# A change to a kernel

A Trainium2 kernel in Tile. Each change is traced through the code before it is run; then its result is given, and at the end why.

## The inputs

From the reference program:

~~~python
kernel_name = 'mk_adj_resnorm_d2_adj_512_871908'
def setup_inputs(seed: int = 0):
    np.random.seed(seed)
    _w = jnp.asarray
    def _rec_inputs():
        import jax
        import jax.numpy as jnp
        _gk = jax.random.key(seed)
        x = -0.001547 + 1.001 * jax.random.normal(jax.random.fold_in(_gk, 1), (128, 128, 512), jnp.float32)
        _a = jax.random.bernoulli(jax.random.fold_in(_gk, 2), 0.0625, (128, 128))
        _a = jnp.logical_or(_a, jnp.swapaxes(_a, -1, -2))
        _a = jnp.logical_or(_a, jnp.eye(128, dtype=bool))
        _af = _a.astype(jnp.float32)
        _af = _af * jax.random.uniform(jax.random.fold_in(_gk, 3), (128, 128), jnp.float32, 0.05, 0.237401)
        adj = _af
        return x, adj
    x, adj = _rec_inputs()
    def _L0_gnn_setup():
        import jax, jax.numpy as jnp
        import numpy as np
        key = jax.random.key(seed)
        k1, k2, k3, k4 = jax.random.split(key, 4)
        B, D, N = (4, 128, 512)
        scale = 1.0 / np.sqrt(2 * D)
        x = jax.random.normal(k1, (B, D, N), dtype=jnp.float32)
        W1 = jax.random.normal(k2, (D, D), dtype=jnp.float32) * scale
        W2 = jax.random.normal(k3, (D, D), dtype=jnp.float32) * scale
        b = jax.random.normal(k4, (D,), dtype=jnp.float32) * scale
        return {'x': x, 'W1': W1, 'W2': W2, 'b': b}
    _L0_gnn_all = _L0_gnn_setup()
    _L0_gnn_in = {k: v for k, v in _L0_gnn_all.items() if k in ('b', )}
    del _L0_gnn_all
    def _L1_gnn_setup():
        import jax, jax.numpy as jnp
        import numpy as np
        B, N, D, H = (16, 1025, 512, 8)
        LN_EPS = 1e-05
        def _make_mask(key, n):
            n_proto = n - 1
            adj = jax.random.bernoulli(key, 0.03, (n_proto, n_proto)).astype(jnp.float32)
            adj = jnp.clip(adj + adj.T + jnp.eye(n_proto, dtype=jnp.float32), 0.0, 1.0)
            mask = jnp.zeros((n, n), dtype=jnp.float32)
            mask = mask.at[0, :].set(1.0).at[:, 0].set(1.0)
            mask = mask.at[1:, 1:].set(adj)
            return mask
        key = jax.random.key(seed)
        ks = jax.random.split(key, 7)
        s = 1.0 / np.sqrt(D)
        return {'x': jax.random.normal(ks[0], (B, N, D), dtype=jnp.float32), 'w_qkv': jax.random.uniform(ks[1], (D, 3 * D), dtype=jnp.float32, minval=-s, maxval=s), 'w_proj': jax.random.uniform(ks[2], (D, D), dtype=jnp.float32, minval=-s, maxval=s), 'b_proj': jnp.zeros((D,), dtype=jnp.float32), 'ln_gamma': jnp.ones((D,), dtype=jnp.float32), 'ln_beta': jnp.zeros((D,), dtype=jnp.float32), 'attn_mask': _make_mask(ks[3], N)}
    _L1_gnn_all = _L1_gnn_setup()
    _L1_gnn_in = {k: v for k, v in _L1_gnn_all.items() if k in ('w_qkv', 'w_proj', 'b_proj', 'ln_gamma', 'ln_beta', )}
    del _L1_gnn_all
    return {
        "x": x,
        "adj": adj,
        "L0_gnn_b": _L0_gnn_in["b"],
        "L1_gnn_w_qkv": _L1_gnn_in["w_qkv"],
        "L1_gnn_w_proj": _L1_gnn_in["w_proj"],
        "L1_gnn_b_proj": _L1_gnn_in["b_proj"],
        "L1_gnn_ln_gamma": _L1_gnn_in["ln_gamma"],
        "L1_gnn_ln_beta": _L1_gnn_in["ln_beta"],
    }
~~~

## The kernel

This version passes the check below.

~~~python
from contextlib import ExitStack
import concourse.bass as bass
import concourse.tile as tile
from concourse import mybir
from concourse.masks import make_identity
from concourse._compat import with_exitstack
FP = mybir.dt.float32
AF = mybir.ActivationFunctionType
ALU = mybir.AluOpType
AX = mybir.AxisListType
H = 8
EPS = 1e-5
MASKED = -1e30
ORDER = ("p1", "p7", "p5", "p6", "p2", "p4", "p3")
B11, T1, B21, B22, T2, T3, T4 = range(7)
RIGHT = {"p1": B11, "p2": B21, "p3": B22, "p4": T4, "p5": T1, "p6": T2, "p7": T3}
BANK = {"p1": "a", "p2": "a", "p7": "c", "p4": "c", "p5": "d", "p3": "d", "p6": "b"}
@with_exitstack
def tile_adj_resnorm_d2(
    ctx: ExitStack,
    tc: tile.TileContext,
    x: bass.AP,
    adj: bass.AP,
    b0: bass.AP,
    w_qkv: bass.AP,
    w_proj: bass.AP,
    b_proj: bass.AP,
    ln_gamma: bass.AP,
    ln_beta: bass.AP,
    out: bass.AP,
):
    nc = tc.nc
    B, T, D = x.shape
    P = 128
    G = 4
    assert T == P and D == 512 and B % G == 0
    NG = B // G
    KC = D // P
    HD = D // H
    HP = H // 2
    scale = HD ** -0.5
    HT = 2 * P
    const = ctx.enter_context(tc.tile_pool(name="const", bufs=1))
    xpool = ctx.enter_context(tc.tile_pool(name="xpool", bufs=17))
    half = ctx.enter_context(tc.tile_pool(name="half", bufs=3))
    work = ctx.enter_context(tc.tile_pool(name="work", bufs=1))
    small = ctx.enter_context(tc.tile_pool(name="small", bufs=6))
    ps_b = ctx.enter_context(tc.tile_pool(name="ps_b", bufs=1, space=bass.MemoryType.PSUM))
    ps_2 = ctx.enter_context(tc.tile_pool(name="ps_2", bufs=1, space=bass.MemoryType.PSUM))
    ps_1 = ctx.enter_context(tc.tile_pool(name="ps_1", bufs=2, space=bass.MemoryType.PSUM))
    xt = {}
    def load_x(b):
        xt[b] = xpool.tile([P, D], FP, tag="xt", name=f"xt_{b}")
        nc.sync.dma_start(xt[b], x[b])
    adj_sb = const.tile([P, P], FP, name="adj_sb")
    b0_sb = const.tile([P, 1], FP, name="b0_sb")
    ident = const.tile([P, P], FP, name="ident")
    make_identity(nc, ident)
    mhalf = const.tile([P, 1], FP, name="mhalf")
    nc.vector.memset(mhalf, -0.5)
    W = {}
    def load_w(name, src):
        w = const.tile([P, 7, 2, HT], FP, name=f"w_{name}")
        W[name] = w
        s = src.rearrange("(h c p) (d f) -> h p d c f", p=P, c=2, d=2)
        for h in range(2):
            for d in range(2):
                nc.sync.dma_start(w[:, 2 * h + d], s[h, :, d])
    def weight_sums(name, engines, first=0):
        w = W[name]
        todo = [(T3, B22, T1), (T1, T1, B11), (T2, B22, T1), (T4, B21, T2)]
        for e, (o, i0, i1) in zip(engines, todo[first:]):
            e.tensor_tensor(w[:, o], w[:, i0], w[:, i1], op=ALU.subtract)
    def load_row(vec, name):
        t = const.tile([P, D], FP, name=name)
        nc.sync.dma_start(t, bass.AP(tensor=vec.tensor, offset=vec.offset, ap=[[0, P], [1, D]]))
        return t
    wsrc = {n: w_qkv[:, i * D : (i + 1) * D] for i, n in enumerate(("q", "k", "v"))}
    wsrc["o"] = w_proj
    nc.sync.dma_start(adj_sb, adj)
    load_x(0)
    load_x(1)
    nc.sync.dma_start(b0_sb, b0.rearrange("(p o) -> p o", o=1))
    load_x(2)
    load_x(3)
    load_w("q", wsrc["q"])
    load_w("k", wsrc["k"])
    load_x(4)
    beta_sb = load_row(ln_beta, "beta_sb")
    load_x(5)
    load_w("v", wsrc["v"])
    load_x(6)
    load_x(7)
    load_w("o", wsrc["o"])
    bproj_sb = load_row(b_proj, "bproj_sb")
    gamma_sb = load_row(ln_gamma, "gamma_sb")
    warm_ps = ps_1.tile([P, P], FP, tag="ps1", name="warm_ps")
    for _ in range(16):
        nc.tensor.transpose(warm_ps, ident, ident)
    adjT_ps = ps_1.tile([P, P], FP, tag="ps1", name="adjT_ps")
    nc.tensor.transpose(adjT_ps, adj_sb, ident)
    adjT = const.tile([P, P], FP, name="adjT")
    nc.scalar.copy(adjT, adjT_ps)
    mask = const.tile([P, P], FP, name="mask")
    mask_b = mask[:, None, :].to_broadcast([P, H, P])
    def stats(src, name):
        st = small.tile([P, 6], FP, tag="bnst", name=f"st_{name}")
        nc.vector.bn_stats(st, src)
        mv = small.tile([P, 2], FP, tag="mv", name=f"mv_{name}", bufs=8)
        nc.vector.bn_aggr(mv, st)
        return mv
    def rstd_of(mv, name):
        r = small.tile([P, 1], FP, tag="rstd", name=f"rstd_{name}", bufs=8)
        nc.gpsimd.tensor_scalar(r, mv[:, 1:2], EPS, None, op0=ALU.add)
        nc.gpsimd.tensor_tensor(r, r, mhalf, op=ALU.pow)
        return r
    norm0 = {}
    pa0 = {}
    def layer0_conv(b, ps=None):
        pa0[b] = ps_1.tile([P, D], FP, tag="ps1", name=f"pa_{b}") if ps is None else ps
        nc.tensor.matmul(pa0[b], adjT, xt[b], start=True, stop=True)
    def layer0_stats(b):
        mv = stats(xt[b], f"0_{b}")
        norm0[b] = mv, rstd_of(mv, f"0_{b}")
    def layer0_shift(b, eng=None):
        eng = eng or nc.gpsimd
        mv, rstd = norm0[b]
        r = small.tile([P, 1], FP, tag="r", name=f"r_{b}")
        nc.vector.tensor_reduce(r, pa0.pop(b), AX.X, ALU.max)
        eng.tensor_scalar(r, r, b0_sb, 0.0, op0=ALU.add, op1=ALU.max)
        m = small.tile([P, 1], FP, tag="m", name=f"m_{b}")
        eng.tensor_tensor(m, mv[:, 0:1], r, op=ALU.add)
        sh = small.tile([P, 1], FP, tag="sh", name=f"sh_{b}")
        eng.tensor_scalar(sh, r, m, rstd, op0=ALU.subtract, op1=ALU.mult)
        norm0[b] = rstd, sh
    def layer0_norm(b):
        rstd, sh = norm0.pop(b)
        nc.scalar.activation(xt[b], xt[b], AF.Identity, bias=sh, scale=rstd)
    xT = {}
    def transpose_x(b):
        h, j = b // 2, b % 2
        if h not in xT:
            xT[h] = half.tile([P, KC, HT], FP, tag="xT", name=f"xT_{h}")
        pt = ps_1.tile([P, KC, P], FP, tag="ps1", name=f"ptx_{b}")
        for c in range(KC):
            nc.tensor.transpose(pt[:, c, :], xt[b][:, c * P : (c + 1) * P], ident)
        nc.scalar.copy(xT[h][:, :, j * P : (j + 1) * P], pt)
    def add_beta(b):
        nc.gpsimd.tensor_tensor(xt[b], xt[b], beta_sb, op=ALU.add)
    lefts = {}
    def left_blocks(key, h0, h1):
        lefts[key] = {"p1": h0[:, 0:2, :], "p2": h0[:, 2:4, :], "a21": h1[:, 0:2, :], "p4": h1[:, 2:4, :]}
    def left_sums(key):
        s = lefts[key]
        def make(p, tag, i0, i1, op, bufs=1):
            s[p] = work.tile([P, 2, HT], FP, tag=tag, name=f"{tag}_{key[0]}{key[1]}", bufs=bufs)
            nc.vector.tensor_tensor(s[p], s[i0], s[i1], op=op)
        make("p7", "s3", "p1", "a21", ALU.subtract)
        make("p5", "s1", "a21", "p4", ALU.add)
        make("p6", "s2", "p5", "p1", ALU.subtract)
        make("p3", "s4", "p2", "p6", ALU.subtract, bufs=2)
    class Block:
        def __init__(self, name, w, left, transposed, dst):
            self.name, self.w, self.left, self.transposed = name, W[w], left, transposed
            self.dst = dst
            self.bank, self.t = {}, {}
        def tmp(self, n):
            self.t[n] = work.tile([P, 2, HT], FP, tag=f"b{n}", name=f"b{n}_{self.name}")
            return self.t[n]
        def multiply(self, p):
            bank, first = BANK[p], BANK[p] not in self.bank
            if first:
                self.bank[bank] = ps_b.tile([P, 2, HT], FP, tag=f"bank_{bank}", name=f"ps{bank}_{self.name}")
            ps, a, w = self.bank[bank], self.left[p], self.w[:, RIGHT[p]]
            for c in range(2):
                cs = slice(c * P, (c + 1) * P)
                for kc in range(2):
                    lhsT, rhs = (w[:, kc, cs], a[:, kc, :]) if self.transposed else (a[:, kc, cs], w[:, kc, :])
                    nc.tensor.matmul(
                        ps[:, c, :], lhsT, rhs, start=(first and c == 0 and kc == 0),
                        stop=(c == 1 and kc == 1), skip_group_check=True,
                    )
        def step(self, p):
            self.multiply(p)
            bank, t = self.bank, self.t
            add = lambda o, i0, i1: nc.vector.tensor_tensor(o, i0, i1, op=ALU.add)
            if p == "p1":
                nc.scalar.copy(self.tmp("t1"), bank["a"])
            elif p == "p7":
                nc.scalar.copy(self.tmp("t7"), bank["c"])
            elif p == "p5":
                add(self.tmp("t57"), bank["d"], t["t7"])
            elif p == "p6":
                add(self.tmp("u2"), bank["b"], t["t1"])
                add(self.dst(1, 1), t["t57"], t["u2"])
            elif p == "p2":
                nc.scalar.copy(self.dst(0, 0), bank["a"])
            elif p == "p4":
                add(self.dst(1, 0), bank["c"], t["u2"])
            elif p == "p3":
                add(self.dst(0, 1), bank["d"], t["u2"])
    qT, kT, vv, oT, oo = {}, {}, {}, {}, {}
    def qk_block(name, store, g):
        for h in (2 * g, 2 * g + 1):
            store[h] = half.tile([P, KC, HT], FP, tag="qkv", name=f"{name}T_{h}", bufs=8)
        dst = lambda t, d: store[2 * g + t][:, 2 * d : 2 * d + 2, :]
        return Block(f"{name}{g}", name, lefts["x", g], True, dst)
    def row_block(name, w, store, left, g, tag, bufs):
        for h in (2 * g, 2 * g + 1):
            store[h] = half.tile([P, 2, D], FP, tag=tag, name=f"{name}_{h}", bufs=bufs)
        dst = lambda t, d: store[2 * g + t][:, :, d * HT : (d + 1) * HT]
        return Block(f"{name}{g}", w, left, False, dst)
    E = {}
    def scores(b):
        h, j = b // 2, b % 2
        ts = slice(j * P, (j + 1) * P)
        psc = ps_2.tile([P, 2, HP, P], FP, tag="ps2", name=f"psc_{b}")
        for hp in range(HP):
            for s in range(2):
                rs = slice(s * HD, (s + 1) * HD)
                nc.tensor.matmul(psc[:, s, hp, :], qT[h][rs, hp, ts], kT[h][rs, hp, ts], start=True, stop=True)
        e = work.tile([P, H, P], FP, tag="e", name=f"e_{b}", bufs=2)
        nc.vector.scalar_tensor_tensor(
            e, psc.rearrange("p s a m -> p (s a) m"), scale, mask_b, op0=ALU.mult, op1=ALU.add,
        )
        nmax = small.tile([P, H], FP, tag="nmax", name=f"nmax_{b}", bufs=2)
        nc.vector.tensor_reduce(nmax, e, AX.X, ALU.max, negate=True)
        E[b] = e, nmax
    def exps(b):
        e, nmax = E[b]
        sums = small.tile([P, H], FP, tag="sums", name=f"sums_{b}", bufs=2)
        for j in range(H):
            nc.scalar.activation(
                e[:, j, :], e[:, j, :], AF.Exp, bias=nmax[:, j : j + 1], accum_out=sums[:, j : j + 1],
            )
        E[b] = e, sums
    def normalize(b):
        e, sums = E[b]
        rsum = small.tile([P, H], FP, tag="rsum", name=f"rsum_{b}", bufs=2)
        nc.vector.reciprocal(rsum, sums)
        nc.vector.tensor_tensor(e, e, rsum[:, :, None].to_broadcast([P, H, P]), op=ALU.mult)
    eT = {}
    def transpose_e(b):
        e, _ = E.pop(b)
        ppt = ps_2.tile([P, H, P], FP, tag="ps2", name=f"ppt_{b}")
        for j in range(H):
            nc.tensor.transpose(ppt[:, j, :], e[:, j, :], ident)
        eT[b] = work.tile([P, H, P], FP, tag="eT", name=f"eT_{b}")
        nc.scalar.copy(eT[b], ppt)
    def attend(b):
        h, j = b // 2, b % 2
        if j == 0:
            oT[h] = half.tile([P, KC, HT], FP, tag="oT", name=f"oT_{h}")
        et = eT.pop(b)
        pav = ps_1.tile([P, HP, P], FP, tag="ps1", name=f"pav_{b}")
        for hp in range(HP):
            for s in range(2):
                hd = 2 * hp + s
                nc.tensor.matmul(
                    pav[s * HD : (s + 1) * HD, hp, :], vv[h][:, j, hd * HD : (hd + 1) * HD],
                    et[:, s * HP + hp, :], start=True, stop=True,
                )
        nc.scalar.copy(oT[h][:, :, j * P : (j + 1) * P], pav)
    F = {}
    def end1(b):
        o = oo[b // 2][:, b % 2, :]
        nc.vector.tensor_tensor(o, o, bproj_sb, op=ALU.add)
        mv = stats(o, f"1_{b}")
        F[b] = mv, rstd_of(mv, f"1_{b}")
    def end2(b):
        o = oo[b // 2][:, b % 2, :]
        mv, rstd = F[b]
        t = work.tile([P, D], FP, tag="t", name=f"t_{b}", bufs=2)
        nc.vector.scalar_tensor_tensor(t, o, mv[:, 0:1], gamma_sb, op0=ALU.subtract, op1=ALU.mult)
        nc.vector.scalar_tensor_tensor(t, t, rstd, o, op0=ALU.mult, op1=ALU.add)
        y = xt[b]
        nc.vector.tensor_tensor(y, t, y, op=ALU.add)
        mv2 = stats(y, f"2_{b}")
        rstd2 = rstd_of(mv2, f"2_{b}")
        sh = small.tile([P, 1], FP, tag="sh2", name=f"sh2_{b}")
        nc.gpsimd.tensor_scalar(sh, mv2[:, 0:1], rstd2, -1.0, op0=ALU.mult, op1=ALU.mult)
        F[b] = rstd2, sh
    def end3(b):
        rstd2, sh = F.pop(b)
        y = xt.pop(b)
        nc.scalar.activation(y, y, AF.Identity, bias=sh, scale=rstd2)
        nc.sync.dma_start(out[b], y)
    wo = W["o"]
    def plain_o(b):
        raise NotImplementedError
    events = []
    def at(i, k, f, *a):
        events.append(((i, k), len(events), f, a))
    def x_sums(g):
        left_blocks(("x", g), xT[2 * g], xT[2 * g + 1])
        left_sums(("x", g))
    def o_sums(g):
        left_blocks(("o", g), oT[2 * g], oT[2 * g + 1])
        left_sums(("o", g))
    def block_at(slot, make, order=ORDER):
        box = []
        at(slot, -0.5, lambda: box.append(make()))
        for k, p in enumerate(order):
            at(slot, k, lambda p=p: box[0].step(p))
    for b in range(B):
        g, j = b // G, b % G
        at(b, 1.1, scores, b)
        at(b, 2.1, exps, b)
        at(b, 5.1, normalize, b)
        at(b + 1, 3.1, transpose_e, b)
        at(b + 1, 5.2, attend, b)
        if g >= 1:
            early = b == G
            pre = G * (g - 2) + 2 + j
            if b >= 2 * G:
                at(pre - 2, 6.1, load_x, b)
            at(pre - 1 + early, 2.2, layer0_conv, b)
            at(pre - 1 + early, 2.3, layer0_stats, b)
            at(pre - 1 + early, 2.4, layer0_shift, b)
            at(pre, 0.1 + 3 * early, layer0_norm, b)
            at(pre, 4.1, transpose_x, b)
            at(pre, 5.3, add_beta, b)
        post = G * (g + 1) + 2 + j
        at(post, 0.2, end1, b)
        at(post, 3.2, end2, b)
        at(post, 6.2, end3, b)
    for g in range(NG):
        if g >= 1:
            at(G * (g - 1) + 1, 6.3, x_sums, g)
        order = ORDER if g else ("p1", "p2", "p7", "p5", "p6", "p4", "p3")
        block_at(G * (g - 1) + 2, lambda g=g: qk_block("q", qT, g), order)
        block_at(G * (g - 1) + 3, lambda g=g: qk_block("k", kT, g))
        block_at(G * g, lambda g=g: row_block("v", "v", vv, lefts["x", g], g, "qkv", 8))
        at(G * (g + 1), 6.3, o_sums, g)
        block_at(G * (g + 1) + 1, lambda g=g: row_block("o", "o", oo, lefts["o", g], g, "o", 3))
    V, GP = nc.vector, nc.gpsimd
    for b, bank in enumerate("abcd"):
        layer0_conv(b, ps_b.tile([P, D], FP, tag=f"bank_{bank}", name=f"pa_{b}"))
    layer0_stats(0)
    layer0_stats(1)
    weight_sums("q", [GP, GP])
    layer0_shift(0, V)
    layer0_norm(0)
    transpose_x(0)
    layer0_stats(2)
    layer0_shift(1, V)
    layer0_norm(1)
    transpose_x(1)
    layer0_stats(3)
    layer0_shift(2, V)
    layer0_norm(2)
    layer0_shift(3, V)
    layer0_norm(3)
    weight_sums("q", [V, V], 2)
    V.tensor_scalar(mask, adj_sb, 0.0, MASKED, op0=ALU.is_equal, op1=ALU.mult)
    xT[1] = half.tile([P, KC, HT], FP, tag="xT", name="xT_1")
    left_blocks(("x", 0), xT[0], xT[1])
    at(-2, -0.3, transpose_x, 2)
    at(-2, 0.1, transpose_x, 3)
    at(-2, 0.2, left_sums, ("x", 0))
    at(-2, 3.3, lambda: [add_beta(b) for b in range(G)])
    at(-2, 3.5, weight_sums, "k", [GP, GP, GP, GP])
    at(-1, 3.5, weight_sums, "v", [GP, GP, GP, GP])
    at(0, 4.5, weight_sums, "o", [GP, GP, GP, GP])
    for _, _, f, a in sorted(events, key=lambda e: e[:2]):
        f(*a)
    last = {}
    for i in list(nc.cur_bb.bb.instructions):
        if i.engine in last:
            tc.add_manual_dep(
                i, last[i.engine],
                mybir.DependencyInfo(mybir.DependencyClass.NoSync, mybir.DependencyReason.DATA),
                reason="order",
            )
        last[i.engine] = i.name
_INS = [
    "x", "adj", "L0_gnn_b", "L1_gnn_w_qkv", "L1_gnn_w_proj", "L1_gnn_b_proj",
    "L1_gnn_ln_gamma", "L1_gnn_ln_beta",
]
def kernel(**inputs):
    import numpy as _np
    import concourse.bacc as _bacc
    import concourse.tile as _tile
    from concourse.bass_utils import run_bass_kernel_spmd as _run
    nc = _bacc.Bacc("TRN2", target_bir_lowering=False, num_devices=1)
    arrays, args = {}, []
    for name in _INS:
        a = _np.ascontiguousarray(inputs[name])
        arrays[f"in_{name}_dram"] = a
        args.append(nc.dram_tensor(f"in_{name}_dram", a.shape, mybir.dt.from_np(a.dtype), kind="ExternalInput").ap())
    args.append(nc.dram_tensor("out_dram", inputs["x"].shape, FP, kind="ExternalOutput").ap())
    with _tile.TileContext(nc) as tc:
        tile_adj_resnorm_d2(tc, *args)
    r = _run(nc, [arrays], core_ids=[0])
    return r.results[0]["out_dram"]
~~~

## The check

Each version is built for the chip and then run in the instruction-level simulator with its race detector on. The run must end, and the outputs must be finite and agree with the reference within bounds. A version can fail by a data race, a semaphore race, a deadlock, NaN or inf, wrong values, a read of memory that it has not written, or a refusal by the build. The simulator fills memory that was never written with NaN and refuses most reads of bytes that still belong to an earlier tile. Tile gives a tile its slot at its first write; tiles of one tag take their slots in the order in which the code first writes them, while other ready work may be reordered; a deadlock over slots is found when the kernel is built. The race detector takes semaphore waits and drains, with what follows from them, as order. Queue order serves between TensorE's matmuls and transposes, except in the row-tile case below; on another engine it does not order a compute instruction's write after an earlier compute instruction's read, whatever the distance. It also counts as data races, when nothing orders them, two engines on one PSUM bank and 32-partition quadrant, reads included; two matmuls from different row tiles of one tiling mode into one bank and quadrant; and two Pool instructions in which different Q7 cores both read or both write the same 16 partitions, the cores being counted from each operand's start partition. A wait on an engine's compute instruction covers its earlier compute instructions. Most reads of SBUF or PSUM bytes last written under another tensor's name are refused, padding included.

## Change 1, to the kernel above

~~~diff
--- before.py
+++ after.py
@@ -12,7 +12,8 @@
 EPS = 1e-5
 MASKED = -1e30
 ORDER = ("p1", "p7", "p5", "p6", "p2", "p4", "p3")
-B11, T1, B21, B22, T2, T3, T4 = range(7)
+B11, T1, B21, B22, T2, T3, T4, KEPT = range(8)
+B12 = {"q": T1, "k": T1, "v": T1, "o": KEPT}
 RIGHT = {"p1": B11, "p2": B21, "p3": B22, "p4": T4, "p5": T1, "p6": T2, "p7": T3}
 BANK = {"p1": "a", "p2": "a", "p7": "c", "p4": "c", "p5": "d", "p3": "d", "p6": "b"}
 @with_exitstack
@@ -60,15 +61,15 @@
     nc.vector.memset(mhalf, -0.5)
     W = {}
     def load_w(name, src):
-        w = const.tile([P, 7, 2, HT], FP, name=f"w_{name}")
+        w = const.tile([P, 8 if name == "o" else 7, 2, HT], FP, name=f"w_{name}")
         W[name] = w
         s = src.rearrange("(h c p) (d f) -> h p d c f", p=P, c=2, d=2)
         for h in range(2):
             for d in range(2):
-                nc.sync.dma_start(w[:, 2 * h + d], s[h, :, d])
+                nc.sync.dma_start(w[:, B12[name] if (h, d) == (0, 1) else 2 * h + d], s[h, :, d])
     def weight_sums(name, engines, first=0):
-        w = W[name]
-        todo = [(T3, B22, T1), (T1, T1, B11), (T2, B22, T1), (T4, B21, T2)]
+        w, b12 = W[name], B12[name]
+        todo = [(T3, B22, b12), (T1, b12, B11), (T2, B22, T1), (T4, B21, T2)]
         for e, (o, i0, i1) in zip(engines, todo[first:]):
             e.tensor_tensor(w[:, o], w[:, i0], w[:, i1], op=ALU.subtract)
     def load_row(vec, name):
@@ -81,22 +82,17 @@
     load_x(0)
     load_x(1)
     nc.sync.dma_start(b0_sb, b0.rearrange("(p o) -> p o", o=1))
-    load_x(2)
-    load_x(3)
+    for b in range(2, G + 2):
+        load_x(b)
     load_w("q", wsrc["q"])
     load_w("k", wsrc["k"])
-    load_x(4)
     beta_sb = load_row(ln_beta, "beta_sb")
-    load_x(5)
     load_w("v", wsrc["v"])
-    load_x(6)
-    load_x(7)
+    load_x(G + 2)
+    load_x(G + 3)
     load_w("o", wsrc["o"])
     bproj_sb = load_row(b_proj, "bproj_sb")
     gamma_sb = load_row(ln_gamma, "gamma_sb")
-    warm_ps = ps_1.tile([P, P], FP, tag="ps1", name="warm_ps")
-    for _ in range(16):
-        nc.tensor.transpose(warm_ps, ident, ident)
     adjT_ps = ps_1.tile([P, P], FP, tag="ps1", name="adjT_ps")
     nc.tensor.transpose(adjT_ps, adj_sb, ident)
     adjT = const.tile([P, P], FP, name="adjT")
@@ -261,10 +257,10 @@
                     et[:, s * HP + hp, :], start=True, stop=True,
                 )
         nc.scalar.copy(oT[h][:, :, j * P : (j + 1) * P], pav)
-    F = {}
+    F, PO = {}, {}
     def end1(b):
         o = oo[b // 2][:, b % 2, :]
-        nc.vector.tensor_tensor(o, o, bproj_sb, op=ALU.add)
+        nc.vector.tensor_tensor(o, PO.pop(b, o), bproj_sb, op=ALU.add)
         mv = stats(o, f"1_{b}")
         F[b] = mv, rstd_of(mv, f"1_{b}")
     def end2(b):
@@ -285,9 +281,19 @@
         y = xt.pop(b)
         nc.scalar.activation(y, y, AF.Identity, bias=sh, scale=rstd2)
         nc.sync.dma_start(out[b], y)
-    wo = W["o"]
     def plain_o(b):
-        raise NotImplementedError
+        h, j = b // 2, b % 2
+        if h not in oo:
+            oo[h] = half.tile([P, 2, D], FP, tag="o", name=f"o_{h}")
+        po = ps_1.tile([P, D], FP, tag="ps1", name=f"po_{b}")
+        for d in range(2):
+            for kc in range(KC):
+                w = W["o"][:, ((B11, KEPT), (B21, B22))[kc // 2][d], kc % 2]
+                nc.tensor.matmul(
+                    po[:, d * HT : (d + 1) * HT], oT[h][:, kc, j * P : (j + 1) * P], w,
+                    start=(d == 0 and kc == 0), stop=(d == 1 and kc == KC - 1), skip_group_check=True,
+                )
+        PO[b] = po
     events = []
     def at(i, k, f, *a):
         events.append(((i, k), len(events), f, a))
@@ -297,11 +303,12 @@
     def o_sums(g):
         left_blocks(("o", g), oT[2 * g], oT[2 * g + 1])
         left_sums(("o", g))
-    def block_at(slot, make, order=ORDER):
+    def block_at(make, places):
         box = []
-        at(slot, -0.5, lambda: box.append(make()))
-        for k, p in enumerate(order):
-            at(slot, k, lambda p=p: box[0].step(p))
+        at(places[0][0], places[0][1] - 0.5, lambda: box.append(make()))
+        for i, k, p in places:
+            at(i, k, lambda p=p: box[0].step(p))
+    in_slot = lambda i, order=ORDER: [(i, k, p) for k, p in enumerate(order)]
     for b in range(B):
         g, j = b // G, b % G
         at(b, 1.1, scores, b)
@@ -310,54 +317,71 @@
         at(b + 1, 3.1, transpose_e, b)
         at(b + 1, 5.2, attend, b)
         if g >= 1:
-            early = b == G
             pre = G * (g - 2) + 2 + j
             if b >= 2 * G:
                 at(pre - 2, 6.1, load_x, b)
-            at(pre - 1 + early, 2.2, layer0_conv, b)
+            if b >= G + 2:
+                at(pre - 1, 2.2, layer0_conv, b)
+            early = b == G
             at(pre - 1 + early, 2.3, layer0_stats, b)
             at(pre - 1 + early, 2.4, layer0_shift, b)
             at(pre, 0.1 + 3 * early, layer0_norm, b)
             at(pre, 4.1, transpose_x, b)
             at(pre, 5.3, add_beta, b)
-        post = G * (g + 1) + 2 + j
-        at(post, 0.2, end1, b)
-        at(post, 3.2, end2, b)
-        at(post, 6.2, end3, b)
+        if g < NG - 1:
+            post = G * (g + 1) + 2 + j
+            at(post, 0.2, end1, b)
+            at(post, 3.2, end2, b)
+            at(post, 6.2, end3, b)
     for g in range(NG):
         if g >= 1:
             at(G * (g - 1) + 1, 6.3, x_sums, g)
         order = ORDER if g else ("p1", "p2", "p7", "p5", "p6", "p4", "p3")
-        block_at(G * (g - 1) + 2, lambda g=g: qk_block("q", qT, g), order)
-        block_at(G * (g - 1) + 3, lambda g=g: qk_block("k", kT, g))
-        block_at(G * g, lambda g=g: row_block("v", "v", vv, lefts["x", g], g, "qkv", 8))
-        at(G * (g + 1), 6.3, o_sums, g)
-        block_at(G * (g + 1) + 1, lambda g=g: row_block("o", "o", oo, lefts["o", g], g, "o", 3))
+        block_at(lambda g=g: qk_block("q", qT, g), in_slot(G * (g - 1) + 2, order))
+        block_at(lambda g=g: qk_block("k", kT, g), in_slot(G * (g - 1) + 3))
+        places = in_slot(G * g)
+        if g == 0:
+            places = [(i // 7, i % 7, p) for i, p in zip((0, 2, 4, 6, 7, 9, 11), ORDER)]
+        block_at(lambda g=g: row_block("v", "v", vv, lefts["x", g], g, "qkv", 8), places)
+        if g < NG - 1:
+            at(G * (g + 1), 6.3, o_sums, g)
+            i = G * (g + 1) + 1
+            places = in_slot(i)
+            if g == NG - 2:
+                places = [(i + n // 7, n % 7, p) for n, p in zip((0, 2, 4, 6, 7, 9, 11), ORDER)]
+            block_at(lambda g=g: row_block("o", "o", oo, lefts["o", g], g, "o", 3), places)
+    for j in range(G):
+        b = B - G + j
+        at(b + 1, 6.4, plain_o, b)
+        at(b + 1, 6.5, end1, b)
+        at(b + 2, 0.6, end2, b)
+        at(b + 2, 3.6, end3, b)
     V, GP = nc.vector, nc.gpsimd
     for b, bank in enumerate("abcd"):
         layer0_conv(b, ps_b.tile([P, D], FP, tag=f"bank_{bank}", name=f"pa_{b}"))
-    layer0_stats(0)
-    layer0_stats(1)
-    weight_sums("q", [GP, GP])
+    start_ps = ps_2.tile([P, 2, D], FP, tag="ps2", name="start_ps")
+    for j in range(2):
+        layer0_conv(G + j, start_ps[:, j])
+    for b in range(3):
+        layer0_stats(b)
     layer0_shift(0, V)
     layer0_norm(0)
-    transpose_x(0)
-    layer0_stats(2)
     layer0_shift(1, V)
     layer0_norm(1)
-    transpose_x(1)
+    transpose_x(0)
     layer0_stats(3)
     layer0_shift(2, V)
     layer0_norm(2)
+    transpose_x(1)
     layer0_shift(3, V)
     layer0_norm(3)
-    weight_sums("q", [V, V], 2)
+    weight_sums("q", [GP, GP, V, V])
     V.tensor_scalar(mask, adj_sb, 0.0, MASKED, op0=ALU.is_equal, op1=ALU.mult)
     xT[1] = half.tile([P, KC, HT], FP, tag="xT", name="xT_1")
     left_blocks(("x", 0), xT[0], xT[1])
-    at(-2, -0.3, transpose_x, 2)
-    at(-2, 0.1, transpose_x, 3)
-    at(-2, 0.2, left_sums, ("x", 0))
+    at(-2, 0.1, transpose_x, 2)
+    at(-2, 0.2, transpose_x, 3)
+    at(-2, 0.3, left_sums, ("x", 0))
     at(-2, 3.3, lambda: [add_beta(b) for b in range(G)])
     at(-2, 3.5, weight_sums, "k", [GP, GP, GP, GP])
     at(-1, 3.5, weight_sums, "v", [GP, GP, GP, GP])
~~~

### Trace

1. Hunks in order.
- Constants: `KEPT` = 7 is added, with a `B12` map giving T1 for q, k and v and KEPT for o.
- `load_w`/`weight_sums`: w_o grows to 8 blocks (+2048 B per partition), and the upper-right block of w_o lands in block 7.
- Loads: x 0..5 are issued before the weights, and 6, 7 after v. `warm_ps` (tag ps1) is removed.
- `end1` takes its source from `PO`. `plain_o` is a real function: ps1 bank, tag `o`, `W["o"]`, `oT`.
- `block_at` takes a list of places; `in_slot` gives the old ones.
- Schedule: conv of b=4,5 moves to the prologue in `start_ps` (tag ps2). The v block of g=0 and the o block of g=NG-2 are stretched over two slots. The last group uses `plain_o`.
- Prologue: stats, shifts, transposes and weight sums of q are reordered, and the transposes of 2 and 3 sit at 0.1 and 0.2.

2. Space. Const: weights 4·14336+2048 = 59392, rows 6144, four 512 B tiles 2048, two small tiles 64. xpool is 17·2048 = 34816. Half: 12288+32768+12288+12288 = 69632. Work: s 10240, b-tags 8192, e 8192, eT 4096, t 4096, total 34816. Small with 32 B padding: 192+256+256+768+192 = 1664. The sum is 208576 B against about 208 KiB, so about 4,200 B remain. PSUM: ps_b 4, ps_2 2, ps_1 2, eight banks as before.

3. Does w_o hold the right blocks? (h,d)=(0,1) goes to 7, the others to 0, 2, 3. The sums become T3 = B22−block 7, T1 = block 7−B11, T2 = B22−T1, T4 = B21−T2. Block 1 is written by the second sum before T2 reads it. For q, k and v the list equals the old one. Values agree.

4. `start_ps`: [P,2,512] fp32 is two banks, each `start_ps[:, j]` one bank with its own `start=True`. xt[4] and xt[5] are loaded earlier. Shifts of b=4 (pre=-2, early) and b=5 (pre=-1) both sit at (-2,2.4), after stats at 2.3 and before their norms at (-2,3.1) and (-1,0.1). The next ps2 tile is psc_0 at (0,1.1), after both reads. Conv of b=6 stays, at (-1,2.2).

5. Prologue order. q0's p1 at (-2,0) reads xT_0 and W block 0, both ready. p2 at (-2,1) reads xT_0. p7 at (-2,2) reads s3, made at 0.3 after the transposes at 0.1 and 0.2. The sums of q are emitted before all events. The removed warm-up transposes fed nobody.

6. v block of g=0: places are (0,0) p1, (0,2) p7, (0,4) p5, (0,6) p6, (1,0) p2, (1,2) p4, (1,4) p3. Slot 1 has no o block, since the first o block is at slot 5. Does attend(0) at (1,5.2) find vv_0 whole? Its halves come at (1,0) and (1,4), so yes. Sums s1..s4 of x,1 come at (1,6.3), after the last use.
Does xT rotate safely? xT has 3 slots; xT_3 is first written by the copy in transpose_x(6) at (0,4.1), and xT_0 is still read by p2 at (1,0). ACT therefore waits for that PE matmul. PE, between them, runs the ptx_6 transposes, p6 (bank b, left free by k0) and then p2, whose bank-a wait is on the t1 copy at (0,0), before the blocked ACT copy. None of these needs the blocked copy, so the wait resolves. xT_4 comes at (2,4.1), after p4 at (1,2).

7. o block of g=NG-2. x has 128 samples, so B=128, NG=32, g=30 and i = 4·31+1 = 125. `places = [(i + n // 7, n % 7, p) ...]` gives p1 (125,0), p7 (125,2), p5 (125,4), p6 (125,6), p2 (126,0), p4 (126,2), p3 (126,4). Which readers follow? For g=30 the branch `if g < NG-1` keeps `post = G * (g + 1) + 2 + j`, so b=120 has post = 126 and end1(120) at (126,0.2).
Is o_60 complete by then? end1 reads `oo[60][:, 0, :]`, all 512 columns. `dst(0, 0)`, columns 0..255, is written by p2's ACT copy at (126,0). `dst(0, 1)`, columns 256..511, is written only by `elif p == "p3": add(self.dst(0, 1), ...)` at (126,4). Events sort by (slot, k), so the code emits end1(120) before that write. `PO.pop(b, o)` returns o itself for b=120, hence the DVE add reads the upper half.

8. Can anything reorder this for the better? Tile tracks dependencies in emitted order, so p3's add becomes a write after end1's accesses, and the final loop keeps DVE in program order as well. Nothing fills columns 256..511 of o_60 first. Tag `o` has three slots, long since used by o_0..o_59, so those bytes belong to an earlier o tile. The read is refused in the simulator. If it were let through, values would be wrong.
In the unstretched version p3 stood at (125,6), ahead of (126,0.2); the stretch moved the producer behind the consumer.

9. Neighbours: end1(121) is at (127,0.2), end1(122) and end1(123) at (128,0.2) and (129,0.2), all after p3. Only b=120 is hit.

10. Could something stop the build earlier? Tag o first writes: o_61 (125,6), o_62 by end1(124) (125,6.5), o_60 (126,0); o_58 and o_59 end by (125,3.2), so three slots are free. o_63 at (127,6.5) follows end2(125) at (127,0.6), which frees o_62. oT_63 at (127,5.2) follows the p2 read of oT_60 at (126,0). ps1: `po` is written at 6.4 and read at 6.5. No cycle is visible.

11. `plain_o`: only the first matmul has `start`, which on the page for PSUM in the Trainium skill clears the bits of the whole bank; the d=1 columns then find clear bits and overwrite. Blocks (B11,KEPT),(B21,B22) match kc//2 and d, and none is overwritten by the sums. oT_62 is complete for column j after attend(b) at (b+1,5.2). This part holds.

12. Weighing: the build should go through, and early slots should run cleanly. The certain fault on every schedule is end1(120) reading the upper half of o_60 before p3 writes it, from a slot that an earlier tile used. The forecast is a refused read of bytes this tile never wrote.

Verdict before the run: it reads memory that it has not written, or goes out of bounds (chance of passing: 4 in 100).

### Result

The version read memory that it had not written, or went out of bounds.

~~~text
RuntimeError: Attempt to read data for sbuf tensor o_60_18357 (id: 3625) accessed memory that's potentially conflicting with
  - o_59_17872 (line 206, id: 3540)
~~~

## Trying a fix

Steps 7 and 8 of the trace found this fault. The refused tensor o_60_18357 (id 3625) is what end1(120) reads at (126, 0.2), before p3 writes columns 256..511 at (126, 4); o_59_17872 (line 206, id 3540) is the earlier tile whose bytes lie there.

~~~diff
--- before.py
+++ after.py
@@ -331,6 +331,7 @@
         if g < NG - 1:
             post = G * (g + 1) + 2 + j
-            at(post, 0.2, end1, b)
-            at(post, 3.2, end2, b)
+            late = b == B - 2 * G
+            at(post, 0.2 + 4 * late, end1, b)
+            at(post, 3.2 + 2 * late, end2, b)
             at(post, 6.2, end3, b)
     for g in range(NG):
~~~

For b=120 the order becomes p3 at (126,4), end1 at 4.2, end2 at 5.2, end3 at 6.2, so both halves of o_60 are written before the read, and the stretch stays. No space changes; o_60 is still released before o_63 is first written at (127,6.5). The short-lived mv, rstd and t tiles only change places with neighbours. The remaining risk is a fault in the last slots, in plain_o or its slots, that the refusal hid. Chance of passing: 91 in 100.

The patched version passed the check.

The pass confirms that `end1(120)` at (126,4.2) now follows p3 at (126,4), and that the last slots hide no second fault under the check; the patched version was not run on a chip. It cures the fault. All of the change is kept; only sample 120 gives up its earlier places for `end1` and `end2`. Ending the stretched o block's `places` before (126,0.2) would be another place to mend, untested.

## Why change 1 failed

The rule is in the code: `sorted(events, key=lambda e: e[:2])` emits by slot and place, so a reader placed ahead of its producer reads too early. In the first kernel the whole block sat in slot 125, with p3 at (125,6).

A chip would be harmed (not run): `end2(120)` at (126,3.2) also precedes p3, so sample 120 would be computed from stale values of the earlier tile.

The trace in hindsight. Step 7 decided it, and step 8 added that the bytes belong to an earlier o tile. Both hold. The result settles step 10's doubt about the build: the program was built and reached this read. The patched version keeps `start_ps`, the `KEPT` block, the stretched v block and `plain_o`, so its pass bears these out under the check. No step rested on left-out lines.

To carry over. When a change spreads a block's steps over more slots, recompute the place of the last step that writes each output tile and compare it with the place of every reader still on the old timetable, above all where only one group is stretched.
